# Shortening the lag between the first-layer and second-layer chunk streams from 8 to 7, with the first-trip schedule of weight preparation, splits, gathers and input loads rearranged around it

A Trainium2 kernel in raw Bass, reviewed for correctness before it was run.

## The reference

~~~python
import numpy as np
import jax
import jax.numpy as jnp
def _softmax(x, axis=-1):
    return jax.nn.softmax(x, axis=axis)
def _gelu(x):
    return jax.nn.gelu(x, approximate=True)
def _silu(x):
    return jax.nn.silu(x)
def _sigmoid(x):
    return jax.nn.sigmoid(x)
def _layernorm(x, axis=-1, eps=1e-05):
    m = jnp.mean(x, axis=axis, keepdims=True)
    v = jnp.var(x, axis=axis, keepdims=True)
    return (x - m) / jnp.sqrt(v + eps)
def _scatter_add(tgt, idx, src, axis=0):
    return tgt.at[idx].add(src)
def _segment_sum(src, seg, n):
    return jax.ops.segment_sum(src, seg, n)
kernel_name = 'mk_rec_standalone_d1_rec_r8_704400'
def setup_inputs(seed: int=0):
    np.random.seed(seed)
    _w = jnp.asarray
    def _rec_inputs():
        import jax
        import jax.numpy as jnp
        _rk = jax.random.key(seed)
        r_inputs = -0.00103678 + 1.00048 * jax.random.normal(jax.random.fold_in(_rk, 1), (512, 40, 16), jnp.float32)
        return r_inputs
    r_inputs = _rec_inputs()
    def _L0_rec_setup():
        import jax, jax.numpy as jnp
        import numpy as np
        B, M, D = (256, 40, 16)
        UNITS = [100, 100, 100]
        W_SCALE = 0.05
        key = jax.random.key(seed)
        ks = jax.random.split(key, 6)
        inputs = jax.random.normal(ks[0], (B, M, D), dtype=jnp.float32)
        W0 = jax.random.normal(ks[1], (M, M, UNITS[0]), dtype=jnp.float32) * W_SCALE
        W1 = jax.random.normal(ks[2], (M, UNITS[0], UNITS[1]), dtype=jnp.float32) * W_SCALE
        W2 = jax.random.normal(ks[3], (M, UNITS[1], UNITS[2]), dtype=jnp.float32) * W_SCALE
        b0 = jnp.zeros((UNITS[0],), dtype=jnp.float32)
        b1 = jnp.zeros((UNITS[1],), dtype=jnp.float32)
        b2 = jnp.zeros((UNITS[2],), dtype=jnp.float32)
        lin_w = jax.random.normal(ks[4], (sum(UNITS), 1), dtype=jnp.float32) * W_SCALE
        lin_b = jnp.zeros((1,), dtype=jnp.float32)
        return {'inputs': inputs, 'W0': W0, 'W1': W1, 'W2': W2, 'b0': b0, 'b1': b1, 'b2': b2, 'lin_w': lin_w, 'lin_b': lin_b}
    _L0_rec_all = _L0_rec_setup()
    _L0_rec_in = {k: v for k, v in _L0_rec_all.items() if k in ('W0', 'W1', 'W2', 'b0', 'b1', 'b2', 'lin_w', 'lin_b')}
    del _L0_rec_all
    return {'r_inputs': r_inputs, 'L0_rec_W0': _L0_rec_in['W0'], 'L0_rec_W1': _L0_rec_in['W1'], 'L0_rec_W2': _L0_rec_in['W2'], 'L0_rec_b0': _L0_rec_in['b0'], 'L0_rec_b1': _L0_rec_in['b1'], 'L0_rec_b2': _L0_rec_in['b2'], 'L0_rec_lin_w': _L0_rec_in['lin_w'], 'L0_rec_lin_b': _L0_rec_in['lin_b']}
def reference(r_inputs, L0_rec_W0, L0_rec_W1, L0_rec_W2, L0_rec_b0, L0_rec_b1, L0_rec_b2, L0_rec_lin_w, L0_rec_lin_b):
    import jax
    import jax.numpy as jnp
    def _L0_rec_ref(inputs, W0, W1, W2, b0, b1, b2, lin_w, lin_b):
        import jax, jax.numpy as jnp
        import numpy as np
        B, M, D = (256, 40, 16)
        UNITS = [100, 100, 100]
        W_SCALE = 0.05
        Ws = [W0, W1, W2]
        bs = [b0, b1, b2]
        base = inputs
        curr = base
        logit = []
        for Wk, bk in zip(Ws, bs):
            z = jnp.einsum('bid,bjd->bdij', base, curr)
            curr = jnp.einsum('bdij,ijh->bhd', z, Wk) + bk[None, :, None]
            logit.append(curr)
        pooled = jnp.sum(jnp.concatenate(logit, axis=1), axis=-1)
        out = pooled @ lin_w + lin_b
        return out
    y = _L0_rec_ref(r_inputs, L0_rec_W0, L0_rec_W1, L0_rec_W2, L0_rec_b0, L0_rec_b1, L0_rec_b2, L0_rec_lin_w, L0_rec_lin_b)
    return y
_drawn_inputs = setup_inputs
def setup_inputs(seed=0):
    import zlib
    import numpy as np
    out = dict(_drawn_inputs(seed))
    spreads = {'L0_rec_b0': (0.0, 0.1), 'L0_rec_b1': (0.0, 0.292), 'L0_rec_b2': (0.0, 0.294)}
    factors = {}
    for name, (base, spread) in spreads.items():
        noise = np.random.default_rng([zlib.crc32(name.encode()), seed]).standard_normal(out[name].shape)
        drawn = base * np.exp(spread * noise) if base else spread * noise
        out[name] = jnp.asarray(drawn.astype(out[name].dtype))
    for name, factor in factors.items():
        out[name] = (out[name] * factor).astype(out[name].dtype)
    return out
~~~

## The kernel before

This version passed the check below.

~~~python
from contextlib import ExitStack
import concourse.bass as bass
from concourse import mybir
B, M, D = 512, 40, 16
H = 100
F = M + 1
J = H + 1
T = 3
C = (F // 2 + 1) // T
P = F + 1
K = T * P
U = D // 2
N = 2 * B
NCH = U * C
SLOTS = 2 * C
LAG = 8
BODY = 2 * C
PRODUCT_AT = 20
C1_AT = 3 * C - LAG
VP = 4
VK = M // VP
VW = 1024
QT = 32
CONST_ROW = M // 4
GI = 5
LOWER = F // 2 + 1
UPPER = F - LOWER
NG = 5
GW = 1024
LAST = (F - 2 * GI * (NG - 1)) * J
W1_CUTS = (0, 1, 2, 3, NG)
DR = 64
LEFT = 2 * (C - 1)
RIGHT = P + T - 1 + C - 1 - F
DW = LEFT + F + RIGHT
DS = 6
WC_CUTS = (0, 1, 3, C)
WQ_CUTS = (0, 2, C)
PREP_CUTS = (0, 2, 4, C)
PREP_AT = (10, 12)
GATHER_AT = 8
GATHER = [(side, t, piece) for piece in range(len(WQ_CUTS) - 1) for t in range(T) for side in range(2)]
LOW_AT = 64
SW = 128 + C - 1
WARM = 20
E_AT = 0
Z_AT = E_AT + DR
ROW_AT = Z_AT + 2 * QT - 1
HOT_AT = ROW_AT + J
B2_AT = HOT_AT + QT
LB_AT = B2_AT + 1
SEL_AT = LB_AT + 1
SMALL = SEL_AT + SW
def build(nc, xa, xw, w0_pairs, w1x, w2h, small, out):
    fp32, f32r = mybir.dt.float32, mybir.dt.float32r
    ALU, ACT = mybir.AluOpType, mybir.ActivationFunctionType
    with ExitStack() as ctx:
        def sb(name, shape, dt=fp32):
            return ctx.enter_context(nc.sbuf_tensor(name, shape, dt))
        def sem(name):
            return ctx.enter_context(nc.semaphore(name))
        z_high = sb("z_high", [128, SLOTS, N], f32r)
        z_low = sb("z_low", [128, SLOTS, N], f32r)
        xb_z = sb("xb_z", [128, C, N])
        x_a = sb("x_a", [128, 2, N])
        wc_high = sb("wc_high", [128, C * J], f32r)
        wc_low = sb("wc_low", [128, C * J], f32r)
        wq_high = sb("wq_high", [128, C * J], f32r)
        wq_low = sb("wq_low", [128, C * J], f32r)
        pair_sb = sb("pair_sb", [128, 2 * C * J])
        w2_d = sb("w2_d", [128, VP * VW])
        w1_post = sb("w1_post", [128, (NG - 1) * GW + LAST])
        small_sb = sb("small_sb", [128, SMALL])
        select_r = sb("select_r", [K, SW], f32r)
        v_rows = sb("v_rows", [128, J])
        v_sb = sb("v_sb", [J, DR])
        const_sb = sb("const_sb", [1, 1])
        ones = sb("ones", [J, 1])
        warm_sb = sb("warm_sb", [128, B], mybir.dt.bfloat16)
        acc = sb("acc", [J, N])
        out_sb = sb("out_sb", [1, B])
        spread = small_sb[:, E_AT:E_AT + DR]
        lw3 = small_sb[0:H, Z_AT + QT - 1:Z_AT + QT]
        lw2_row = small_sb[0:H, ROW_AT:ROW_AT + J]
        lw2_hot = small_sb[0:H, HOT_AT:HOT_AT + QT]
        b2 = small_sb[0:H, B2_AT:B2_AT + 1]
        linb = small_sb[0:1, LB_AT:LB_AT + 1]
        select_sb = small_sb[0:K, SEL_AT:SEL_AT + SW]
        w0_sides = pair_sb.ap().rearrange("p (c s j) -> p c s j", s=2, j=J)
        q_sides = pair_sb.ap().rearrange("p (s n) -> p s n", s=2)
        x_split = z_high[:, SLOTS - 1, :]
        c1_sb = [w1_post[0:J, i * N:(i + 1) * N] for i in range(2)]
        prod = w1_post[0:J, 2 * N:3 * N]
        c1_ps = [ctx.enter_context(nc.psum_tensor(f"c1_ps{i}", [128, N], fp32)) for i in range(2)]
        q_ps = [ctx.enter_context(nc.psum_tensor(f"q_ps{i}", [128, N], fp32)) for i in range(2)]
        sel_ps = (q_ps[0], c1_ps[1])
        warm_ps = q_ps[1][:, 0:B]
        v_ps = q_ps[1][:, 0:J]
        vt_ps = q_ps[1][0:J, B:B + DR]
        const_ps = q_ps[1][0:1, N - 1:N]
        d_ps = [q_ps[1][:, i * B:i * B + GI * J] for i in range(2)]
        out_ps = c1_ps[0][0:1, 0:B]
        d_dram = nc.dram_tensor("d_dram", [DR, DW * J], fp32, kind="Internal")
        xb_loaded = [sem(f"xb_loaded{c}") for c in range(C)]
        xa_loaded = [sem(f"xa_loaded{i}") for i in range(2)]
        w0_loaded = [sem(f"w0_loaded{i}") for i in range(len(WC_CUTS) - 1)]
        w1_loaded = [sem(f"w1_loaded{i}") for i in range(len(W1_CUTS) - 1)]
        w2_loaded = [sem(f"w2_loaded{i}") for i in range(VP)]
        small_loaded, selected = sem("small_loaded"), sem("selected")
        d_stored, d_stored_pool = sem("d_stored"), sem("d_stored_pool")
        dpair_loaded = [sem(f"dpair_loaded{i}") for i in range(len(WQ_CUTS) - 1)]
        out_stored = sem("out_stored")
        v_multiplied, v_rows_copied = sem("v_multiplied"), sem("v_rows_copied")
        v_turned, v_copied = sem("v_turned"), sem("v_copied")
        const_done = sem("const_done")
        const_copied, select_rounded = sem("const_copied"), sem("select_rounded")
        dgroup_done, dgroup_copied = sem("dgroup_done"), sem("dgroup_copied")
        dgroup_copied_dve = sem("dgroup_copied_dve")
        wc_sums, wc_highs, wc_ready = sem("wc_sums"), sem("wc_highs"), sem("wc_ready")
        wq_sums, wq_highs, wq_ready = sem("wq_sums"), sem("wq_highs"), sem("wq_ready")
        last_sums, last_highs, last_ready = sem("last_sums"), sem("last_highs"), sem("last_ready")
        filled, equals_cleared = sem("filled"), sem("equals_cleared")
        z_done, high_done, low_done = sem("z_done"), sem("high_done"), sem("low_done")
        c1_done, c1_psum_free, c1_copied = sem("c1_done"), sem("c1_psum_free"), sem("c1_copied")
        z_slots_free, q_psum_free = sem("z_slots_free"), sem("q_psum_free")
        xa_high, xa_split = sem("xa_high"), sem("xa_split")
        acc_done = sem("acc_done")
        last_q_done = sem("last_q_done")
        last_done, total_done, out_ready = sem("last_done"), sem("total_done"), sem("out_ready")
        block = ctx.enter_context(nc.Block())
        def gather_d(eng, side, t, piece):
            c0 = max(WQ_CUTS[piece], 1 if side == 1 and t == 0 else 0)
            c1 = WQ_CUTS[piece + 1]
            a, b = LEFT - (C - 1) * t, LEFT + t + c0
            row, column, c_step = (a, b, 1) if side == 0 else (b, a, DW)
            src = bass.AP(tensor=d_dram, offset=(row * DW + column) * J,
                          ap=[[(DW + 1) * J, P], [c_step * J, c1 - c0], [1, J]])
            eng.dma_start(q_sides[P * t:P * (t + 1), side, c0 * J:c1 * J].rearrange("p (c j) -> p c j", j=J), src
                         ).then_inc(dpair_loaded[piece], 16)
        def store_d(eng, upper, column, first, n, stored, rows=(0, DR)):
            r0, r1 = rows
            eng.dma_start(d_dram[r0:r1, column * J:(column + n) * J],
                         w2_d[DR * upper + r0:DR * upper + r1, first * J:(first + n) * J]).then_inc(stored, 16)
        def chunks(tile, c0, c1):
            return tile[0:K, c0 * J:c1 * J].rearrange("p (c j) -> p c j", j=J)
        @block.sync
        def _(sp):
            def load_xa(u, par):
                sp.dma_start(x_a[:, par, :], xa[:, bass.ds(u * N, N)]).then_inc(xa_loaded[par], 16)
            def load_xb(u, c):
                sp.dma_start(xb_z[:, c, :], xw[c:c + 128, bass.ds(u * N, N)]).then_inc(xb_loaded[c], 16)
            def load_w0(i):
                cols = slice(WC_CUTS[i] * 2 * J, WC_CUTS[i + 1] * 2 * J)
                sp.dma_start(pair_sb[:, cols], w0_pairs[:, cols]).then_inc(w0_loaded[i], 16)
            def load_w2(i):
                cols = slice(i * VW, (i + 1) * VW)
                sp.dma_start(w2_d[:, cols], w2h[:, cols]).then_inc(w2_loaded[i], 16)
            def load_w1(i):
                cols = slice(W1_CUTS[i] * GW, min(W1_CUTS[i + 1] * GW, (NG - 1) * GW + LAST))
                sp.dma_start(w1_post[:, cols], w1x[:, cols]).then_inc(w1_loaded[i], 16)
            load_xa(0, 0)
            load_xb(0, 0)
            load_w0(0)
            sp.dma_start(small_sb[:, :], small).then_inc(small_loaded, 16)
            for i in range(1, len(WC_CUTS) - 1):
                load_w0(i)
            for i in range(VP):
                load_w2(i)
            for i in range(len(W1_CUTS) - 1):
                load_w1(i)
            load_xa(1, 1)
            for c in range(2):
                sp.wait_ge(low_done, c + 1)
                load_xb(1, c)
            sp.wait_ge(dgroup_copied, 1)
            sp.wait_ge(dgroup_copied_dve, 1)
            store_d(sp, 0, LEFT, 0, 2 * GI, d_stored)
            store_d(sp, 1, LEFT + LOWER, 0, 2 * GI, d_stored)
            store_d(sp, 0, LEFT + F, 0, RIGHT, d_stored, (32, DR))
            sp.wait_ge(dgroup_copied, 2)
            sp.wait_ge(dgroup_copied_dve, 2)
            store_d(sp, 0, LEFT + 2 * GI, 2 * GI, 2 * GI, d_stored)
            store_d(sp, 1, LEFT + LOWER + 2 * GI, 2 * GI, 2 * GI, d_stored)
            sp.wait_ge(dgroup_copied, 3)
            store_d(sp, 0, LEFT + 4 * GI, 4 * GI, LOWER - 4 * GI, d_stored)
            sp.wait_ge(equals_cleared, 1)
            sp.wait_ge(d_stored, 16 * DS)
            sp.wait_ge(d_stored_pool, 16)
            for side, t, piece in GATHER:
                if piece == 1 and (side, t) == (0, 0):
                    sp.wait_ge(low_done, 3)
                    load_xb(1, 2)
                if side == 0 or piece > 0:
                    gather_d(sp, side, t, piece)
            for c in range(3, C):
                sp.wait_ge(low_done, c + 1)
                load_xb(1, c)
            with sp.Fori(0, U // 2 - 1) as it:
                for par in range(2):
                    u = it * 2 + (2 + par)
                    sp.wait_ge(z_done, (it * 2 + (1 + par)) * C)
                    load_xa(u, par)
                    for c in range(C):
                        sp.wait_ge(low_done, (it * 2 + (1 + par)) * C + (c + 1))
                        load_xb(u, c)
            sp.wait_ge(out_ready, 1)
            sp.dma_start(out, out_sb[:, :]).then_inc(out_stored, 16)
            sp.wait_ge(out_stored, 16)
        @block.vector
        def _(dve):
            def form(it, m):
                u, c = divmod(m, C)
                dve.wait_ge(xa_loaded[u % 2], it * 16 + 16 * (u // 2 + 1))
                if 0 < m < C:
                    dve.wait_ge(selected, m)
                    x_b = sel_ps[m % 2][0:K, :]
                else:
                    dve.wait_ge(xb_loaded[c], it * 32 + 16 * (u if c > 0 else u + 1))
                    x_b = xb_z[0:K, c, :]
                nc.vector.tensor_tensor(xb_z[0:K, c, :], x_a[0:K, u % 2, :], x_b, ALU.mult).then_inc(z_done, 1)
            def split(it, m):
                c = m % C
                dve.wait_ge(high_done, it * BODY + (m + 1))
                dve.wait_ge(z_slots_free, it * BODY + (m + 1))
                nc.vector.tensor_tensor(z_low[0:K, m % SLOTS, :], xb_z[0:K, c, :],
                                        z_high[0:K, m % SLOTS, :].bitcast(fp32), ALU.subtract).then_inc(low_done, 1)
            def product(it, u):
                dve.wait_ge(z_slots_free, it * BODY + (SLOTS + C * (u + 1)))
                dve.wait_ge(c1_copied, it * 2 + (u + 1))
                dve.wait_ge(acc_done, it * 2 + (u + 1))
                nc.vector.tensor_tensor(prod, q_ps[u % 2][0:J, :], c1_sb[u % 2], ALU.mult).then_inc(q_psum_free, 1)
                dve.wait_ge(q_psum_free, it * 2 + (u + 3))
                nc.vector.tensor_tensor(acc[:, :], acc[:, :], prod, ALU.add).then_inc(acc_done, 1)
            def last_product(cols):
                nc.vector.tensor_tensor(prod[:, cols], q_ps[1][0:J, cols], c1_sb[1][:, cols],
                                        ALU.mult).then_inc(last_done, 1)
            def split_x():
                dve.wait_ge(xa_high, 1)
                nc.vector.tensor_tensor(x_split[LOW_AT:K], x_a[LOW_AT:K, 0, :], x_split[LOW_AT:K].bitcast(fp32),
                                        ALU.subtract).then_inc(xa_split, 1)
            def copy_d(g):
                dve.wait_ge(dgroup_done, g + 1)
                nc.vector.tensor_copy(w2_d[:, g * GI * J:(g + 1) * GI * J], d_ps[g % 2]).then_inc(dgroup_copied_dve, 1)
            def first_weights(i):
                cols = slice(PREP_CUTS[i] * J, PREP_CUTS[i + 1] * J)
                dve.wait_ge(dpair_loaded[i], 16 * sum(g[2] == i for g in GATHER))
                nc.vector.tensor_tensor(q_sides[0:K, 0, cols], q_sides[0:K, 0, cols], q_sides[0:K, 1, cols],
                                        ALU.add).then_inc(wq_sums, 1)
                dve.wait_ge(wq_sums, i + 1)
                nc.vector.tensor_copy(wq_high[0:K, cols], q_sides[0:K, 0, cols]).then_inc(wq_highs, 1)
                dve.wait_ge(wq_highs, i + 1)
                nc.vector.tensor_tensor(wq_low[0:K, cols], q_sides[0:K, 0, cols], wq_high[0:K, cols].bitcast(fp32),
                                        ALU.subtract).then_inc(wq_ready, 1)
            def products(it, m0):
                for m in range(m0, m0 + BODY):
                    if m == 5:
                        copy_d(1)
                    form(it, m)
                    if m == 5:
                        copy_d(3)
                    if m == 0:
                        split_x()
                        split(it, 0)
                    if m >= PRODUCT_AT and (m - PRODUCT_AT) % C == 0:
                        product(it, (m - PRODUCT_AT) // C)
                    if m > 1:
                        split(it, m - 1)
                    if m in PREP_AT:
                        first_weights(PREP_AT.index(m))
            products(0, 0)
            with dve.Fori(0, NCH // BODY - 1) as it:
                products(it, BODY)
            split(0, NCH - 1)
            product(0, U - 2)
            dve.wait_ge(acc_done, U)
            nc.vector.tensor_tensor(acc[:, 0:B], acc[:, 0:B], acc[:, B:N], ALU.add).then_inc(acc_done, 1)
            dve.wait_ge(c1_copied, U)
            dve.wait_ge(last_q_done, 1)
            last_product(slice(0, B))
            dve.wait_ge(last_done, 1)
            dve.wait_ge(acc_done, U + 1)
            nc.vector.tensor_tensor(acc[:, 0:B], acc[:, 0:B], prod[:, 0:B], ALU.add).then_inc(acc_done, 1)
            dve.wait_ge(last_q_done, 2)
            last_product(slice(B, B + B // 2))
            last_product(slice(B + B // 2, N))
        @block.scalar
        def _(act):
            def round_high(it, m):
                act.wait_ge(z_done, it * BODY + (m + 1))
                act.wait_ge(z_slots_free, it * BODY + (m + 1))
                nc.scalar.activation(z_high[0:K, m % SLOTS, :], xb_z[0:K, m % C, :], ACT.Copy).then_inc(high_done, 1)
            def copy_c1(it, u):
                act.wait_ge(c1_done, it * 2 + (u + 1))
                if u >= 1:
                    act.wait_ge(q_psum_free, it * 2 + (u + 1))
                nc.scalar.activation(c1_sb[u % 2], c1_ps[u % 2][0:J, :], ACT.Copy).then_inc(c1_copied, 1)
                act.wait_ge(c1_copied, it * 2 + (u + 1))
                act.sem_inc(c1_psum_free, 1)
            def copy_d(g):
                rows, n = (2 * DR, GI * J) if g < NG - 1 else (DR, J)
                act.wait_ge(dgroup_done, g + 1)
                nc.scalar.activation(w2_d[0:rows, g * GI * J:g * GI * J + n], d_ps[g % 2][0:rows, 0:n],
                                     ACT.Copy).then_inc(dgroup_copied, 1)
            act.wait_ge(xa_loaded[0], 16)
            nc.scalar.activation(x_split[0:K], x_a[0:K, 0, :], ACT.Copy).then_inc(xa_high, 1)
            round_high(0, 0)
            act.wait_ge(small_loaded, 16)
            nc.scalar.activation(select_r[:, :], select_sb, ACT.Copy).then_inc(select_rounded, 1)
            for i in range(len(WC_CUTS) - 1):
                act.wait_ge(wc_sums, i + 1)
                nc.scalar.activation(chunks(wc_high, WC_CUTS[i], WC_CUTS[i + 1]),
                                     w0_sides[0:K, WC_CUTS[i]:WC_CUTS[i + 1], 0, :], ACT.Copy).then_inc(wc_highs, 1)
            round_high(0, 1)
            round_high(0, 2)
            act.wait_ge(v_multiplied, 1)
            nc.scalar.activation(v_rows[:, :], v_ps, ACT.Copy).then_inc(v_rows_copied, 1)
            act.wait_ge(const_done, 1)
            act.wait_ge(v_turned, 1)
            nc.scalar.activation(v_sb[:, :], vt_ps, ACT.Copy).then_inc(v_copied, 1)
            nc.scalar.activation(const_sb[:, :], const_ps, ACT.Identity, bias=linb,
                                 scale=float(D)).then_inc(const_copied, 1)
            round_high(0, 3)
            copy_d(0)
            round_high(0, 4)
            copy_d(2)
            copy_d(4)
            act.wait_ge(dgroup_copied, 3)
            act.wait_ge(dgroup_copied_dve, 2)
            for m in range(5, BODY):
                if m == GATHER_AT:
                    act.wait_ge(equals_cleared, 1)
                    act.wait_ge(d_stored, 16 * DS)
                    act.wait_ge(d_stored_pool, 16)
                    for t in range(T):
                        gather_d(act, 1, t, 0)
                if m == C:
                    act.wait_ge(z_done, C)
                    act.sem_inc(q_psum_free, 2)
                    act.sem_inc(c1_psum_free, 2)
                if m == C1_AT:
                    copy_c1(0, 0)
                round_high(0, m)
            with act.Fori(0, NCH // BODY - 1) as it:
                for m in range(BODY, 2 * BODY):
                    if (m - C1_AT) % C == 0:
                        copy_c1(it, (m - C1_AT) // C)
                    round_high(it, m)
            copy_c1(0, U - 1)
            act.wait_ge(total_done, 1)
            nc.scalar.activation(out_sb[:, :], out_ps, ACT.Identity, bias=const_sb[0:1, 0:1]).then_inc(out_ready, 1)
        @block.gpsimd
        def _(pool):
            nc.gpsimd.memset(ones[:, :], 1.0)
            nc.gpsimd.memset(warm_sb[:, :], 0.0).then_inc(filled, 1)
            nc.gpsimd.memset(acc[:, :], 0.0).then_inc(acc_done, 1)
            nc.gpsimd.sem_inc(z_slots_free, SLOTS)
            for i in range(len(WC_CUTS)):
                if i < len(WC_CUTS) - 1:
                    side = w0_sides[0:K, WC_CUTS[i]:WC_CUTS[i + 1], :, :]
                    pool.wait_ge(w0_loaded[i], 16)
                    nc.gpsimd.tensor_tensor(side[:, :, 0, :], side[:, :, 0, :], side[:, :, 1, :],
                                            ALU.add).then_inc(wc_sums, 1)
                if i > 0:
                    c0, c1 = WC_CUTS[i - 1], WC_CUTS[i]
                    pool.wait_ge(wc_highs, i)
                    nc.gpsimd.tensor_tensor(chunks(wc_low, c0, c1), w0_sides[0:K, c0:c1, 0, :],
                                            chunks(wc_high, c0, c1).bitcast(fp32), ALU.subtract).then_inc(wc_ready, 1)
            pool.wait_ge(wc_ready, len(WC_CUTS) - 1)
            nc.gpsimd.memset(q_sides[0:P, 1, 0:J], 0.0).then_inc(equals_cleared, 1)
            pool.wait_ge(equals_cleared, 1)
            pool.wait_ge(dgroup_copied, 2)
            pool.wait_ge(dgroup_copied_dve, 2)
            store_d(pool, 1, 0, UPPER - LEFT, LEFT, d_stored_pool, (0, 32))
            cols = slice(PREP_CUTS[2] * J, PREP_CUTS[3] * J)
            pool.wait_ge(dpair_loaded[1], 16 * sum(g[2] == 1 for g in GATHER))
            nc.gpsimd.tensor_tensor(q_sides[0:K, 0, cols], q_sides[0:K, 0, cols], q_sides[0:K, 1, cols],
                                    ALU.add).then_inc(last_sums, 1)
            pool.wait_ge(last_sums, 1)
            nc.gpsimd.tensor_copy(wq_high[0:K, cols], q_sides[0:K, 0, cols]).then_inc(last_highs, 1)
            pool.wait_ge(last_highs, 1)
            nc.gpsimd.tensor_tensor(wq_low[0:K, cols], q_sides[0:K, 0, cols], wq_high[0:K, cols].bitcast(fp32),
                                    ALU.subtract).then_inc(last_ready, 1)
        @block.tensor
        def _(pe):
            def chunk_products(ps, high, low, m):
                c, slot = m % C, m % SLOTS
                for k, (w, z) in enumerate(((high, z_high), (low, z_high), (high, z_low))):
                    for h in range(2):
                        last = nc.tensor.matmul(ps[0:J, h * B:(h + 1) * B], w[0:K, c * J:(c + 1) * J],
                                                z[0:K, slot, h * B:(h + 1) * B],
                                                start=(c == 0 and k == 0), stop=(c == C - 1 and k == 2))
                return last
            def last_q(m, cols):
                c, slot = m % C, m % SLOTS
                for k, (w, z) in enumerate(((wq_high, z_high), (wq_low, z_high), (wq_high, z_low))):
                    last = nc.tensor.matmul(q_ps[1][0:J, cols], w[0:K, c * J:(c + 1) * J], z[0:K, slot, cols],
                                            start=False, stop=(c == C - 1 and k == 2))
                return last
            def c1_chunk(it, m):
                u, c = divmod(m, C)
                if m in WC_CUTS[:-1]:
                    pe.wait_ge(wc_ready, WC_CUTS.index(m) + 1)
                pe.wait_ge(high_done, it * BODY + (m + 1))
                pe.wait_ge(low_done, it * BODY + (m + 1))
                if c == 0 and u >= 1:
                    pe.wait_ge(c1_psum_free, it * 2 + (u + 1))
                last = chunk_products(c1_ps[u % 2], wc_high, wc_low, m)
                if c == C - 1:
                    last.then_inc(c1_done, 1)
            def q_chunk(it, m):
                u, c = divmod(m, C)
                if m in PREP_CUTS[:2]:
                    pe.wait_ge(wq_ready, PREP_CUTS.index(m) + 1)
                if m == PREP_CUTS[2]:
                    pe.wait_ge(last_ready, 1)
                if c == 0:
                    pe.wait_ge(q_psum_free, it * 2 + (u + 1))
                chunk_products(q_ps[u % 2], wq_high, wq_low, m).then_inc(z_slots_free, 1)
            def select_xb(m):
                if m == 1:
                    pe.wait_ge(select_rounded, 1)
                    pe.wait_ge(xa_split, 1)
                if m > 2:
                    pe.wait_ge(z_done, m - 1)
                for h in range(2):
                    cols = slice(h * B, (h + 1) * B)
                    last = nc.tensor.matmul(sel_ps[m % 2][:, cols], select_r[:, m:m + 128], x_split[0:K, cols],
                                            start=True, stop=True)
                last.then_inc(selected, 1)
            def constant():
                nc.tensor.matmul(const_ps, lw3, b2, start=True, stop=True).then_inc(const_done, 1)
            def warm():
                nc.tensor.matmul(warm_ps, warm_sb[:, 0:128], warm_sb[:, :], start=True, stop=True)
            def v_piece(i):
                if i == 0:
                    nc.tensor.matmul(v_ps[0:QT, :], lw2_hot, lw2_row, start=True, stop=False)
                pe.wait_ge(w2_loaded[i], 16)
                first = i * (VW - VK * J)
                for k in range(i * VK, (i + 1) * VK):
                    n, tile = divmod(k, 4)
                    last = nc.tensor.matmul(v_ps[QT * tile:QT * (tile + 1), :],
                                            small_sb[0:H, Z_AT + QT - 1 - n:Z_AT + 2 * QT - 1 - n],
                                            w2_d[0:H, first + k * J:first + (k + 1) * J],
                                            start=(n == 0 and tile > 0), stop=(n == M // 4 - 1))
                if i == VP - 1:
                    last.then_inc(v_multiplied, 1)
            def turn_v():
                pe.wait_ge(v_rows_copied, 1)
                nc.tensor.matmul(vt_ps, v_rows[:, :], spread, start=True, stop=True).then_inc(v_turned, 1)
            def d_group(g):
                if g == 0:
                    pe.wait_ge(v_copied, 1)
                if g == 1:
                    pe.wait_ge(const_copied, 1)
                if g in W1_CUTS:
                    pe.wait_ge(w1_loaded[W1_CUTS.index(g)], 16)
                if g in (2, 4):
                    pe.wait_ge(dgroup_copied, g // 2)
                if g == 3:
                    pe.wait_ge(dgroup_copied_dve, 1)
                n = (GI if g < NG - 1 else 1) * J
                first = g * GW
                last = nc.tensor.matmul(d_ps[g % 2][0:DR, 0:n], v_sb[:, :], w1_post[0:J, first:first + n],
                                        start=True, stop=True)
                if g < NG - 1:
                    last = nc.tensor.matmul(d_ps[g % 2][DR:2 * DR, 0:n], v_sb[:, :],
                                            w1_post[0:J, first + n:first + 2 * n], start=True, stop=True)
                last.then_inc(dgroup_done, 1)
            pe.wait_ge(filled, 1)
            for _ in range(WARM):
                warm()
            select_xb(1)
            select_xb(2)
            v_piece(0)
            c1_chunk(0, 0)
            select_xb(3)
            v_piece(1)
            select_xb(4)
            v_piece(2)
            v_piece(3)
            constant()
            select_xb(5)
            turn_v()
            d_group(0)
            d_group(1)
            select_xb(6)
            d_group(2)
            d_group(3)
            d_group(4)
            for m in range(1, LAG):
                c1_chunk(0, m)
            whole = (NCH - LAG) // BODY
            with pe.Fori(0, whole) as it:
                for m in range(LAG, LAG + BODY):
                    q_chunk(it, m - LAG)
                    c1_chunk(it, m)
            for m in range(LAG + whole * BODY, NCH):
                q_chunk(0, m - LAG)
                c1_chunk(0, m)
            for m in range(NCH - LAG, NCH - 2):
                q_chunk(0, m)
            for h in range(2):
                last_q(NCH - 2, slice(h * B, (h + 1) * B))
                last_q(NCH - 1, slice(h * B, (h + 1) * B)).then_inc(last_q_done, 1)
            pe.wait_ge(acc_done, U + 2)
            pe.wait_ge(c1_psum_free, U + 2)
            nc.tensor.matmul(out_ps, ones[:, :], acc[:, 0:B], start=True, stop=False)
            for i in range(2):
                pe.wait_ge(last_done, i + 2)
                last = nc.tensor.matmul(out_ps[:, i * B // 2:(i + 1) * B // 2], ones[:, :],
                                        prod[:, B + i * B // 2:B + (i + 1) * B // 2], start=False, stop=(i == 1))
            last.then_inc(total_done, 1)
def kernel(r_inputs, L0_rec_W0, L0_rec_W1, L0_rec_W2, L0_rec_b0, L0_rec_b1, L0_rec_b2, L0_rec_lin_w, L0_rec_lin_b):
    import numpy as np
    import concourse.bacc as bacc
    from concourse.bass_utils import run_bass_kernel_spmd
    x, w0, w1, w2, b0, b1, b2, lw, lb = (np.asarray(a) for a in (
        r_inputs, L0_rec_W0, L0_rec_W1, L0_rec_W2, L0_rec_b0, L0_rec_b1, L0_rec_b2, L0_rec_lin_w, L0_rec_lin_b))
    f = x.dtype
    xt = np.ones((F, D * B), f)
    xt[:M] = x.transpose(1, 2, 0).reshape(M, D * B)
    r = np.arange(K)
    t, p = r // P, r % P
    real = p < F
    a = (p - (C - 1) * t) % F
    xa = np.zeros((128, D * B), f)
    xa[:K][real] = xt[a[real]]
    xw = np.ascontiguousarray(xt[np.arange(SW) % F])
    full = np.zeros((F, F, J), f)
    full[:M, :M, :H] = w0
    full[M, M, :H] = b0
    full[M, M, H] = 1
    w0_pairs = np.zeros((128, C, 2, J), f)
    for c in range(C):
        b = (r + c) % F
        w0_pairs[:K, c, 0] = full[a, b]
        w0_pairs[:K, c, 1] = full[b, a]
    w0_pairs[:P, 0, 1] = 0
    w0_pairs[:K][~real] = 0
    w1f = np.zeros((128, F, J), f)
    w1f[:H, :M, :H] = w1.transpose(2, 0, 1)
    w1f[:H, M, H] = b1
    w1f[H, M, :H] = lw[:H, 0]
    w1x = np.zeros((128, (NG - 1) * GW + LAST), f)
    for g in range(NG):
        groups = [np.arange(g * GI, min((g + 1) * GI, LOWER)), np.arange(LOWER + g * GI, min(LOWER + (g + 1) * GI, F))]
        part = w1f[:, np.concatenate(groups)].reshape(128, -1)
        w1x[:, g * GW:g * GW + part.shape[1]] = part
    w2h = np.zeros((128, VP, VW), f)
    w2j = np.zeros((H, M, J), f)
    w2j[:, :, :H] = w2.transpose(2, 0, 1)
    w2h[:H, :, :VK * J] = w2j.reshape(H, VP, VK * J)
    small = np.zeros((128, SMALL), f)
    feature = (np.arange(DR) - LEFT) % F
    home = np.where(feature < M, QT * (feature % 4) + feature // 4, CONST_ROW)
    small[home, E_AT + np.arange(DR)] = 1
    small[:H, Z_AT + QT - 1] = lw[2 * H:, 0]
    small[0, ROW_AT:ROW_AT + H] = lw[H:2 * H, 0]
    small[0, ROW_AT + H] = 1
    small[0, HOT_AT + CONST_ROW] = 1
    small[:H, B2_AT] = b2
    small[0, LB_AT] = lb[0]
    for first in (0, 2 * P):
        small[first:first + F, SEL_AT:] = a[first:first + F, None] == np.arange(SW) % F
    arrays = {
        "xa": xa, "xw": xw, "w0_pairs": w0_pairs.reshape(128, 2 * C * J), "w1x": w1x,
        "w2h": w2h.reshape(128, VP * VW), "small": small,
    }
    nc = bacc.Bacc("TRN2", target_bir_lowering=False, num_devices=1)
    args = {n: nc.dram_tensor(n, v.shape, mybir.dt.from_np(v.dtype), kind="ExternalInput").ap()
            for n, v in arrays.items()}
    out = nc.dram_tensor("out", (1, B), mybir.dt.float32, kind="ExternalOutput").ap()
    build(nc, out=out, **args)
    r = run_bass_kernel_spmd(nc, [arrays], core_ids=[0])
    return r.results[0]["out"].reshape(B, 1)
~~~

## The change

The change lets the second-layer stream start one chunk earlier, so the tensor engine has less to drain after its last first-layer chunk. To have the second-layer weights ready in time, the gathers move ahead of chunk 7 and the vector engine prepares the weights at chunks 7 and 9. The splits around that point are reordered so chunks 6 and 7 reach the tensor engine without waiting behind later work. The first two reloads of `xb_z` now go out between the gathers, so the piece-0 gathers do not queue behind them.

~~~diff
--- before.py
+++ after.py
@@ -12,12 +12,12 @@
 U = D // 2
 N = 2 * B
 NCH = U * C
 SLOTS = 2 * C
-LAG = 8
+LAG = 7
 BODY = 2 * C
 PRODUCT_AT = 20
-C1_AT = 3 * C - LAG
+C1_AT = 2 * C - 1
 VP = 4
 VK = M // VP
 VW = 1024
 QT = 32
@@ -36,10 +36,10 @@
 DS = 6
 WC_CUTS = (0, 1, 3, C)
 WQ_CUTS = (0, 2, C)
 PREP_CUTS = (0, 2, 4, C)
-PREP_AT = (10, 12)
-GATHER_AT = 8
+PREP_AT = (7, 9)
+GATHER_AT = 7
 GATHER = [(side, t, piece) for piece in range(len(WQ_CUTS) - 1) for t in range(T) for side in range(2)]
 LOW_AT = 64
 SW = 128 + C - 1
 WARM = 20
@@ -168,11 +168,8 @@
                 load_w2(i)
             for i in range(len(W1_CUTS) - 1):
                 load_w1(i)
             load_xa(1, 1)
-            for c in range(2):
-                sp.wait_ge(low_done, c + 1)
-                load_xb(1, c)
             sp.wait_ge(dgroup_copied, 1)
             sp.wait_ge(dgroup_copied_dve, 1)
             store_d(sp, 0, LEFT, 0, 2 * GI, d_stored)
             store_d(sp, 1, LEFT + LOWER, 0, 2 * GI, d_stored)
@@ -187,13 +184,16 @@
             sp.wait_ge(d_stored, 16 * DS)
             sp.wait_ge(d_stored_pool, 16)
             for side, t, piece in GATHER:
                 if piece == 1 and (side, t) == (0, 0):
-                    sp.wait_ge(low_done, 3)
-                    load_xb(1, 2)
+                    sp.wait_ge(low_done, 1)
+                    load_xb(1, 0)
+                if piece == 1 and (side, t) == (1, 1):
+                    sp.wait_ge(low_done, 2)
+                    load_xb(1, 1)
                 if side == 0 or piece > 0:
                     gather_d(sp, side, t, piece)
-            for c in range(3, C):
+            for c in range(2, C):
                 sp.wait_ge(low_done, c + 1)
                 load_xb(1, c)
             with sp.Fori(0, U // 2 - 1) as it:
                 for par in range(2):
@@ -254,20 +254,25 @@
             def products(it, m0):
                 for m in range(m0, m0 + BODY):
                     if m == 5:
                         copy_d(1)
+                    if m == C:
+                        split(it, C - 1)
                     form(it, m)
                     if m == 5:
                         copy_d(3)
                     if m == 0:
                         split_x()
                         split(it, 0)
                     if m >= PRODUCT_AT and (m - PRODUCT_AT) % C == 0:
                         product(it, (m - PRODUCT_AT) // C)
-                    if m > 1:
+                    if m == PREP_AT[0]:
+                        first_weights(0)
+                        split(it, C)
+                    elif m > 1 and m != C + 1:
                         split(it, m - 1)
-                    if m in PREP_AT:
-                        first_weights(PREP_AT.index(m))
+                    if m == PREP_AT[1]:
+                        first_weights(1)
             products(0, 0)
             with dve.Fori(0, NCH // BODY - 1) as it:
                 products(it, BODY)
             split(0, NCH - 1)
~~~

## The check

The check is the build for the chip, then a run in the instruction-level simulator with its race detector on. The run must end, and the outputs must be finite and agree with the reference within bounds. The ways it can end:

A. it passes
B. a data race: two accesses to the same memory (SBUF, PSUM or DRAM) that nothing orders, a PSUM bank conflict among them
C. a semaphore race: a wait that different increments can meet, or an increment or clear that is not ordered with a wait and can change what the wait sees
D. deadlock or hang: instructions wait on each other for ever, whether the build finds the cycle, the simulator stops, or the run times out
E. NaN or inf turns up in an output or on the way
F. wrong values: finite, but they differ from the reference by more than the check allows
G. a read of memory that was never written or still holds another tile's data, or an access out of bounds
H. the build refuses the kernel: no space, an operand or instruction that the hardware rules do not allow, or a check of the builder such as low-precision accumulation
I. the chip stops the program with an error

## The review, before the run

Constants: C = 7, SLOTS = BODY = 14, NCH = 56, U = 8. `C1_AT` is 13 before and after, because 3·7−8 = 2·7−1.

**Splits on the vector engine (most rearranged).** In the first trip the order is split 0 at m=0 and splits 1 to 5 at m=2 to 6. At m=7 it is split 6, form 7, `first_weights(0)`, split 7. m=8 has no split, m=9 has split 8 and then `first_weights(1)`, and m=10 to 13 have splits 9 to 12. The loop's m=14 does split 13. Each chunk is split once and in order, so `low_done` still counts chunks. In the loop m runs from 14 to 27, so none of the `C`, `C + 1` or `PREP_AT` tests fires. Split 7 waits for `high_done` 8, which follows `z_done` 8, so it is ordered behind form 7.

**Deadlock around m=7.**
- Split 6 needs `round_high(0, 6)`, which ScalarE issues before its gather block.
- ScalarE at m=7 waits for `d_stored` 96, `d_stored_pool` and `equals_cleared`. These rest on `dgroup_copied` 3, `dgroup_copied_dve` 2 and `wc_ready` 3, all complete without chunk 7.
- Form 7 needs `xb_loaded[0]` 32. SP issues `load_xb(1, 0)` after its three piece-0 gathers and `low_done` 1.
- `first_weights(0)` needs 96 on `dpair_loaded[0]`: three gathers from SP and three from ScalarE, all issued before `round_high(0, 7)`.
- `first_weights(1)` needs six SP gathers, all issued ahead of `load_xb(1, 2)`. Form 9 waits for that load, and it needs only `low_done` 3.
- The two `sem_inc(..., 2)` calls now follow the gathers. Only `q_chunk(0)`, `c1_chunk(7)` and later work wait on them.

**Reloads of `xb_z`.** Each chunk of u=1 is loaded once: c=0 and c=1 inside GATHER, c=2 to 6 after it. Each waits for `low_done` c+1. Split c waited for `high_done` c+1, so both readers have finished. No store relied on the removed early waits; the stores have their own `dgroup_copied` waits.

**Tensor engine trips.** `whole` = 49 // 14 = 3. The loop covers q chunks 0 to 41 and c1 chunks 7 to 48. The tail covers q 42 to 48 with c1 49 to 55, then q 49 to 53, then `last_q` for 54 and 55. Every chunk appears once, and slots and PSUM parity agree with the unrolled indices. Each q chunk reads a slot whose `high_done` and `low_done` the same engine waited for earlier.

**PSUM.**
- `c1_chunk(7)` takes `c1_ps[1]` and `q_chunk(0)` takes `q_ps[0]`, both former select buffers. Both wait for increments behind `act.wait_ge(z_done, C)`, so form 6 has read the last select.
- `c1_chunk(14)` needs `c1_psum_free` 3, given by `copy_c1(0, 0)` at m=13 after chunk 6.
- `q_chunk(14)` needs `q_psum_free` 3, given by product 0.
- At the end, `c1_chunk(49)` needs 8, which is 2 plus copies 0 to 5. `q_chunk(49)` needs 8, which is 2 plus products 0 to 5. Both arrive.

**Product and copy cycle.** Product 0 at m=20 waits for `z_slots_free` 21, which is q chunk 6. That chunk follows `c1_chunk(12)`, which needs split 12 at m=13. The copy of u=1 at m=20 needs `c1_chunk(13)` and hence split 13 at m=14. The copy of u=2 at m=27 needs `c1_chunk(20)` and hence split 20 at m=21, plus product 0. No wait points forward. The final product 6 waits for 63, and q chunks 0 to 48 give 14 + 49 = 63.

**Weights.** `first_weights` touches columns 0 to 2 and 2 to 4, and GpSimd touches 4 to 7, so they are disjoint. The cleared block is ordered through the gathers' `equals_cleared` wait. PE waits for `wq_ready` 1 and 2 and `last_ready` at q chunks 0, 2 and 4.

**Numerics.** Accumulation order, start flags, shapes and dtypes are unchanged.

The place deserving least trust is the m=7 to m=9 sequence, where three engines and the SP queue wait on one another. The chain above is acyclic.

A 92%, B 2%, C 1%, D 3%, E 0.3%, F 1%, G 0.4%, H 0.2%, I 0.1%.

Forecast: A

## The result

The version passed the check. It also gave the right result on a Trainium2 chip.

## An earlier try

An earlier version of this change deadlocked:

~~~text
DeadlockException: Deadlock detected!
simulate(): machine quiescent with 5 timeline(s) still parked — deadlock:
  core 0 I-1286: parked on SemWait { wait: SyncWait { sync_type: semaphore, id: 158, ant_name: Some("acc_done"), wait_mode: sem_ge_imm, wait_value: Some(10), wait_reg: None }, receive_overhead_ns: 12 }
  core 0 I-1306: parked on SemWait { wait: SyncWait { sync_type: semaphore, id: 96, ant_name: Some("barrier_Pool_Activation_PE_DVE_SP_gather"), wait_mode: sem_ge_imm, wait_value: Some(4), wait_reg: None }, receive_overhead_ns: 8 }
  core 0 I-240: parked on SemWait { wait: SyncWait { sync_type: semaphore, id: 162, ant_name: Some("out_ready"), wait_mode: sem_ge_imm, wait_value: Some(1), wait_reg: None }, receive_overhead_ns: 0 }
  core 0 I-512: parked on SemWait { wait: SyncWait { sync_type: semaphore, id: 153, ant_name: Some("c1_copied"), wait_mode: sem_ge_imm, wait_value: Some(8), wait_reg: None }, receive_overhead_ns: 11 }
  core 0 I-695: parked on SemWait { wait: SyncWait { sync_type: semaphore, id: 153, ant_name: Some("c1_copied"), wait_mode: sem_ge_imm, wait_value: Some(8), wait_reg: None }, receive_overhead_ns: 4 }
[cut]
~~~

From that version to this one:

~~~diff
--- before.py
+++ after.py
@@ -16,7 +16,7 @@
 LAG = 7
 BODY = 2 * C
 PRODUCT_AT = 20
-C1_AT = 3 * C - LAG
+C1_AT = 2 * C - 1
 VP = 4
 VK = M // VP
 VW = 1024
~~~

## Which parts matter

Each of these was run through the same check:

- the change without its part at lines 16 to 19 (from `LAG = 8`) of the kernel before: passed the check
- the change without its part at lines 172 to 174 (from `for c in range(2):`) of the kernel before: failed with a data race ("RaceCondition: Single-core race (core 0) / WRITE(xb_z) without proper synchronization with prior op WRITE(xb_z) which is DVE instruction #18, but this WRITE is only synchronized with DVE instructions through #13. The current op is SDMA packets on HWDGE queue of SP (qSPDynamicHW) engines 0,1,2,3,4,5,6,7,8,9,10,11,12,13,14,15 (#26 on engine 0). / Prior Instruction I-298 : DVE TensorTensor wait:S[xb_loaded0]>=32 out=[dt.float32@xb_z_set:[[7168, 126], [1, 1024]]] in=[dt.float32@x_a_set+1024:[[2048, 126], [1, 1024]], dt.float32@xb_z_set:[[7168, 126], [1, 1024")
- the change without its part at lines 191 to 195 (from `sp.wait_ge(low_done, 3)`) of the kernel before: deadlocked ("DeadlockException: Deadlock detected! / simulate(): machine quiescent with 9 timeline(s) still parked — deadlock: /   core 0 I-122: parked on SemWait { wait: SyncWait { sync_type: semaphore, id: 150, ant_name: Some("low_done"), wait_mode: sem_ge_reg, wait_value: None, wait_reg: Some("SP_tmp_119") }, receive_overhead_ns: 0 }")

## Why

**Copies of the first-layer sums.** The earlier try decides this point, and it differs in one line. With `LAG = 7`, `C1_AT = 3 * C - LAG` gives 14.

ScalarE's unrolled part runs `range(5, BODY)`, so m stops at 13 and `copy_c1(0, 0)` is never emitted there. Its loop runs m from 14 to 27 and copies at 14 and 21. Three trips make six copies, u = 0 to 5, and after the loop comes `copy_c1(0, U - 1)`. That is seven copies; u = 6 has none.

The last copy raises `c1_copied` to 7, and the next line inside it waits for 8. DVE folds `acc`, which takes `acc_done` to 9, then stops at `dve.wait_ge(c1_copied, U)`. PE waits later for `acc_done` 10, whose increment lies behind DVE's stopped wait, and SP waits for `out_ready`. The dump shows these values: two waits for `c1_copied` 8, one for `acc_done` 10, one for `out_ready`.

With `C1_AT = 2 * C - 1`, which is 13, one copy falls in the unrolled part. The loop copies at m = 20 and 27, and one copy follows: 1 + 6 + 1 = 8.

**Reloads of `xb_z`.** Each chunk of u = 1 must be loaded exactly once, after the split of the same chunk of u = 0 and before its own form. `load_xb(1, 0)` waits for `low_done` 1 and `load_xb(1, 1)` for 2. Both now sit between the gathers, and `for c in range(2, C)` loads the rest. Form 7 waits for `xb_loaded[0]` at 32. The first load had reached 16 before form 0, so 32 means that the second has landed whole.

Keeping the removed early loop as well loads chunks 0 and 1 twice. Form 7 is released by the first reload and writes its product into chunk 0, and the second reload can overwrite it. The race report fits. The prior write waits for `xb_loaded0` at 32 and reads `x_a_set+1024`. Counting DVE's tensor operations from one, waits left out, #13 is `copy_d(3)`, the newest DVE work that SP has waited for, and #18 is form 7.

Leaving out the new loads issues no reload of chunks 0 and 1. SP's straight-line waits need at most `low_done` 7, and split 6 comes ahead of form 7, so SP gets through to its loop. There it waits for `low_done` 8, which is split 7. In DVE's order split 7 stands behind form 7, which waits for a load that was never issued. The printed line, a `low_done` wait held in a register, agrees.

**Vector order at m = 7 to 9.** Split 6 precedes form 7, split 7 follows `first_weights(0)`, and split 8 comes at m = 9. Each chunk is split once and in order, so a `low_done` value still names a chunk. A repeated split would let PE pass its wait early; a missing one would leave the last wait short. Neither slip was run.

**Weights.** `first_weights(0)` waits for 96 on `dpair_loaded[0]`: three gathers from SP and three from ScalarE at `GATHER_AT`. ScalarE issues them before `round_high(0, 7)`, and split 7 needs that rounding. Putting split 7 ahead of `first_weights(0)` would not by itself close a cycle.

**What is not settled.** The version with lines 16 to 19 left out has lag 8 and `C1_AT` 13, and it passed. The rearranged first trip therefore does not depend on lag 7. The changed `PREP_AT` and `GATHER_AT` and the new split order were not left out in any run shown, so whether correctness needs them is open. Nothing printed gives the time gained.

## On a chip

A chip run was made and gave the right result, which leaves open whether other runs with other timing agree. By the Trainium skill's PSUM page, colliding reads near the edge of an overlap can return wrong data without an error. Against that, the code orders each reuse of `c1_ps` and `q_ps` that passes between engines by a semaphore wait.

## The review in hindsight

The forecast was right. Two steps carried it. One is "Each chunk of u=1 is loaded once: c=0 and c=1 inside GATHER, c=2 to 6 after it"; the two failing runs with a part left out break exactly that, once with a double load and once with a missing one. The other is "`C1_AT` is 13 before and after", the line on which the earlier try deadlocked.

There is one real gap. The review noted that 13 was unchanged but did not say why it must not follow the lag, and it never added up the copies. It counted "copies 0 to 5" against `c1_psum_free` and placed the copies of u=1 and u=2 at m=20 and 27, but gave no total for `c1_copied`. The sum 1 + 6 + 1 = 8 against `dve.wait_ge(c1_copied, U)` was available from `range(5, BODY)`, the loop bounds and the final `copy_c1(0, U - 1)`.

It named m=7 to m=9 as the place deserving least trust. That was reasonable for a chain of four instruction streams, and both load faults strike first at form 7, inside it. What the failing runs broke were counts, though: copies over all trips, and loads per chunk.

## What to carry to other kernels

When a pipeline lag changes, evaluate every constant derived from it and check that each peeled step still falls inside the unrolled range. Then add the prologue, all loop trips and the tail against the final wait. When a reload moves from one place in a queue to another, count the loads per buffer: a second load can race with the consumer that the first one released, and a missing one can leave that consumer waiting for ever.
